# A change to a kernel

A Trainium2 kernel in raw Bass. Each change is traced through the code before it is run; then its result is given, and at the end why.

## The inputs

From the reference program:

~~~python
kernel_name = 'mk_gps_d1_gnn_r8_18a735'
~~~

The reference program's inputs, by name, type and shape:

~~~text
x: float32 [6250, 256]
src: int32 [100000]
dst: int32 [100000]
L0_gnn_W: float32 [256, 256]
L0_gnn_a_src: float32 [8, 32]
L0_gnn_a_dst: float32 [8, 32]
L0_gnn_gamma: float32 [256]
L0_gnn_beta: float32 [256]
L0_mix_w_qkv: float32 [768, 256, 5]
L0_mix_bn_gamma: float32 [768]
L0_mix_bn_beta: float32 [768]
L0_mix_w_dw: float32 [768, 1, 5]
L0_mix_w_pw: float32 [768, 32, 1]
L0_mix_w_res: float32 [256, 512, 1]
L0_mix_b_res: float32 [256]
L0_ffn_attention_mask: float32 [8, 1, 1, 512]
L0_ffn_wr: float32 [256, 1]
L0_ffn_br: float32 [1]
L0_ffn_w1: float32 [256, 1024]
L0_ffn_b1: float32 [1024]
L0_ffn_w2: float32 [1024, 256]
L0_ffn_b2: float32 [256]
~~~

## The kernel

This version passes the check below. Parts that the changes do not touch are left out, as marked.

~~~python
from contextlib import ExitStack
import numpy as np
import concourse.bass as bass
from concourse import mybir
F32 = mybir.dt.float32
I32 = mybir.dt.int32
ALU = mybir.AluOpType
ACT = mybir.ActivationFunctionType
P = 128
N = 6250
D = 256
KD = D // P
E = 100000
# ... lines 14 to 17 left out
NT = -(-N // P)
# ... lines 19 to 21 left out
ET = -(-E // (16 * P)) * 16
EG = 16
NG = ET // EG
VT = ET + NT - 1
VG = VT // EG
# ... lines 27 to 37 left out
assert VT % EG == 0 and VT == 832 and NTP * P == 512 * NB
class Count:
    def __init__(self, sem, per, by=1):
        self.sem, self.per, self.by = sem, per, by
    def wait(self, eng, i, c):
        eng.wait_ge(self.sem, (i * self.per + c) * self.by)
    def wait_before(self, eng, i, c):
        if not (isinstance(i, int) and i == 0):
# ... lines 46 to 48 left out
        self.eng, self.sem, self.base, self.k = eng, sem, 0, 0
# ... lines 50 to 69 left out
def build(nc, A, out):
    with ExitStack() as ctx:
# ... lines 72 to 75 left out
        def dram(name, shape, dt=F32):
            return nc.dram_tensor(name, shape, dt).ap()
# ... lines 78 to 88 left out
        src_sb = sb("src_sb", [P, VT + 2 * EG], I32)
        dst_f = sb("dst_f", [P, VT])
# ... lines 91 to 93 left out
        tau_i = sb("tau_i", [1, NT - 1], I32)
# ... lines 95 to 98 left out
        idx = sb("idx", [P, 4, EG], I32)
        grab = sb("grab", [P, 4, EG, H])
# ... lines 101 to 123 left out
def prologue(nc, ctx, sem, L):
    A, pb, ident, ones, xn, sc = L["A"], L["pb"], L["ident"], L["ones"], L["xn"], L["sc"]
    iota_f, pcol, dst_f, nt_f, nodecol = (L[k] for k in ("iota_f", "pcol", "dst_f", "nt_f", "nodecol"))
# ... lines 127 to 136 left out
    first_i = area.take(ET, dt=I32)
    cmp = area.take(ET)
# ... lines 139 to 160 left out
    with nc.Block() as block:
        @block.sync
        def _(sp):
            for j in range(4):
                sp.dma_start(xn[:, j * XT:(j + 1) * XT, :],
                             A["x"].rearrange("(t p) d -> p t d", p=P)[:, j * XT:(j + 1) * XT, :]).then_inc(x_in[j], 16)
            sp.dma_start(W_sb[:, :, 0:D], A["W"].rearrange("(k p) n -> p k n", p=P)).then_inc(w_in, 16)
            for j, name in enumerate(("a_src", "a_dst")):
                sp.dma_start(a_sb[:, j, :], A[name].to_broadcast([P, D])).then_inc(w_in, 16)
            sp.dma_start(first_i, A["first"].to_broadcast([P, ET])).then_inc(edge_in, 16)
            sp.dma_start(dst_i, A["dst_cols"]).then_inc(edge_in, 16)
            sp.dma_start(L["src_sb"][:, :], A["src_cols"]).then_inc(edge_in, 16)
# ... lines 173 to 194 left out
        def _(v):
# ... lines 196 to 241 left out
            ch.do(nc.vector.tensor_scalar(nt_f[:, 0:ET], first_i, float(NT - 1), None, ALU.min))
            ch.step(nc.vector.tensor_copy(nt_f[:, ET:VT], iota_f[:, 1:NT]))
            ch.step(nc.vector.tensor_copy(dst_f[:, :], dst_i))
            ch.do(nc.vector.tensor_scalar(pcol[:, 1:2], pcol[:, 0:1], 1.0, None, ALU.add))
            ch.do(nc.vector.tensor_scalar(cmp, nt_f[:, 0:ET], pcol[:, 1:2], None, ALU.is_lt))
# ... lines 247 to 252 left out
            ch.step(nc.vector.tensor_copy(L["tau_i"][0:1, :], tau_f[0:1, :]))
            ch.do(nc.vector.tensor_scalar(nodecol[:, :], nt_f[:, :], float(P), pcol[:, 0:1], ALU.mult, ALU.add))
            ch.do(nc.vector.tensor_tensor(nodecol[:, ET:VT], nodecol[:, ET:VT], L["never"][:, :], ALU.add))
# ... lines 256 to 317 left out
class Mix:
# ... lines 319 to 334 left out
        self.sp = area.take(4, 512)
# ... lines 336 to 363 left out
        self.order = (2, 3, 0, 1, 4, 5)
# ... lines 365 to 368 left out
    def loads(self, sp):
        A = self.L["A"]
        sp.dma_start(self.wq, A["w_qkv"].rearrange("(k p) c -> p k c", p=P)).then_inc(self.w_in, 16)
        sp.dma_start(self.wres, A["w_res"].rearrange("(k p) c -> p k c", p=P)).then_inc(self.w_in, 16)
        sp.dma_start(self.brow, A["b_res"].to_broadcast([P, D])).then_inc(self.w_in, 16)
        for j, name in enumerate(("bn_gamma", "bn_beta", "w_dw")):
            sp.dma_start(self.bn[:, j, :], A[name]).then_inc(self.w_in, 16)
        sp.wait_ge(self.pw_zero, 2)
        for b in range(4):
            sp.dma_start(self.pwbd[32 * b:32 * b + 32, :, 32 * b:32 * b + 32],
                         A["w_pw"][32 * b:32 * b + 32]).then_inc(self.pw_in, 16)
# ... lines 380 to 469 left out
    def pe_start(self, pe):
        mm, pb, ones = self.nc.tensor.matmul, self.pb, self.ones
        def colsum(i, us=(0, 1)):
            for u in us:
                self.h_ready.wait(pe, i, u + 1)
                first = isinstance(i, int) and i == 0 and u == 0
# ... lines 476 to 483 left out
        def gram(i, us=(0, 1)):
            for u in us:
                self.hc_ready.wait(pe, i, u + 1)
                first = isinstance(i, int) and i == 0 and u == 0
# ... lines 488 to 635 left out
    def dve(self, ch, i, q):
        v, pb, rt = self.nc.vector, self.pb, self.rt
        rs = self.sc[:, 1, :]
        if q == 0:
            self.fx_stored.wait_before(v, i, 1)
            self.fx_sq.wait_before(v, i, 4)
            v.tensor_tensor(self.hrow, self.xn[:, bass.ds(4 * i, BLK), :],
                            rs[:, bass.ds(4 * i, BLK)].unsqueeze(2).to_broadcast([P, BLK, D]), ALU.mult)\
# ... lines 644 to 684 left out
            ch.do(v.tensor_tensor(r2, r2, r0, ALU.mult))
            ch.do(v.tensor_scalar(r2, r2, MINN, None, ALU.max))
            ch.step(v.tensor_scalar(r3, r2, CAP, None, ALU.min))
            ch.do(v.reciprocal(r2, r2))
            ch.do(v.tensor_tensor(r3, r3, r2, ALU.mult))
            v.tensor_tensor(r3, r3, r0, ALU.mult).then_inc(self.f_ready.sem, 1)
            self.fT.wait(v, i, 1)
            v.tensor_copy(self.fcol, pb[5][:, ::P]).then_inc(self.fT_out.sem, 1)
            self.fT_out.wait(v, i, 1)
            for j in range(BLK):
                self.res.wait(v, i, 2 * (j // 2) + 2)
                v.scalar_tensor_tensor(self.hrow[:, j, :], pb[2 + j // 2][:, (j % 2) * D:(j % 2 + 1) * D],
                                       self.fcol[:, j:j + 1], self.brow, ALU.mult, ALU.add).then_inc(self.res_out.sem, 1)
    def rest(self, fn, eng, i, groups):
        for q in range(len(groups), 4):
            fn(eng, i, q)
def edges_and_mix(nc, ctx, sem, L):
    A, pb, ident, ones, xn, sc = L["A"], L["pb"], L["ident"], L["ones"], L["xn"], L["sc"]
    iota_f, dst_f, nt_f, nodecol, E_all = (L[k] for k in ("iota_f", "dst_f", "nt_f", "nodecol", "E_all"))
    src_sb, idx, grab, sde, r1, r2, r3 = (L[k] for k in ("src_sb", "idx", "grab", "sde", "r1", "r2", "r3"))
    sat_d, et_d, tau_i = L["sat_d"], L["et_d"], L["tau_i"]
    TA = NB
    NX = NT - 1
    small = L["Area"](L["r4"])
    dstb = small.take(EG * P, dt=I32)
    st = small.take(EG, P)
    edge_pre = small.take(2, EG * H)
    satb = small.take(2, EG * H)
    cols = small.take(16)
    same = r1[:, 0:CH + 1]
    tmp = r1[:, CH + 8:2 * CH + 8]
    dstx = r2[:, 0:CH + 2].bitcast(I32)
    pre = r2[:, 0:CH]
    score = r3[:, 0:CH]
    PR = 4
    TB = VT // (4 * PR)
    rows = r3[:, CH:CH + 4 * PR * TAB].rearrange("p (q e d) -> p q e d", q=4, e=PR)
    acc = r1[:, 0:NT * TAB].rearrange("p (t d) -> p t d", d=TAB)
    S = L["r4"][:, 0:2 * PR * P].rearrange("p (u e n) -> p u e n", u=2, e=PR)
    msg = L["r4"][:, 2 * PR * P:2 * PR * (P + TAB)].rearrange("p (u e d) -> p u e d", u=2, e=PR)
    etb = L["r4"][:, 0:1024].rearrange("p (u t e) -> p u t e", u=2, t=4)
    carry = L["r4"][:, 1024:2048].rearrange("p (j e) -> p j e", e=P)
    idx_in = [Count(sem(f"idx_in{q}"), 1, 16) for q in range(4)]
    grabbed = [Count(sem(f"grabbed{q}"), EG, 16) for q in range(4)]
    copied = [Count(sem(f"copied{q}"), 1, 16) for q in range(4)]
    gate = sem("gate")
    dst_in = Count(sem("dst_in"), 4, 16)
    st_built = Count(sem("st_built"), 4)
    sde_ready = Count(sem("sde_ready"), 4)
    sde_used = Count(sem("sde_used"), 4)
    score_ready = Count(sem("score_ready"), 4)
    scT_ready = Count(sem("scT_ready"), 4)
    scT_out = Count(sem("scT_out"), 4)
    sat_stored = [Count(sem(f"sat_stored{u}"), 2, 16) for u in range(2)]
    x_dst_in, x_cols_in = [sem(f"x_dst_in{j}") for j in range(3)], sem("x_cols_in")
    x_built, x_sde, x_used = sem("x_built"), sem("x_sde"), sem("x_used")
    dve2 = sem("dve2")
    dst_chunks_in, sat_in = sem("dst_chunks_in"), sem("sat_in")
    r2_free = sem("r2_free")
    diag_ready, diag_sum = sem("diag_ready"), sem("diag_sum")
    shifted, weighed, et_out = sem("shifted"), sem("weighed"), sem("et_out")
    et_in = [Count(sem(f"et_in{u}"), 1, 64) for u in range(2)]
    etT_ready, etT_out = Count(sem("etT_ready"), 2), Count(sem("etT_out"), 2)
    e_extra = sem("e_extra")
    bidx_in = [Count(sem(f"bidx_in{q}"), 1, 16) for q in range(4)]
    row_in = [Count(sem(f"row_in{q}"), PR, 16) for q in range(4)]
    msg_ready = Count(sem("msg_ready"), 4)
    summed = Count(sem("summed"), 4)
    added = Count(sem("added"), 4 * PR)
    acc_zero = sem("acc_zero")
    mixed = sem("mixed")
    MIX = Mix(nc, sem, L)
    PER_TURN = MIX.DVE_STEPS + 4
    def groups(i):
        return range(4) if not isinstance(i, int) or i < TA - 1 else range(NG - 4 * (TA - 1))
    def all_turns(eng, body):
        body(0)
        with eng.Fori(1, TA - 1) as i:
            body(i)
        body(TA - 1)
# ... lines 765 to 800 stand in the diff
                sp.dma_start(idx[:, q, 0:PR], src_sb[:, q * PR:(q + 1) * PR]).then_inc(bidx_in[q].sem, 16)
            sp.wait_ge(r2_free, 1)
            for h in range(H):
                sp.dma_start(dstx[16 * h:16 * (h + 1), :], A["dst_chunks"]).then_inc(dst_chunks_in, 16)
            for u in range(2):
                sp.wait_ge(sat_stored[u].sem, 16 * (NG + 1) // 2)
            sp.wait_ge(mixed, 1)
            sp.dma_start(score, sat_d.rearrange("h t e -> (h t e)").rearrange("(p f) -> p f", p=P)).then_inc(sat_in, 16)
            W4 = CH // 4
            for k in range(4):
                sp.wait_ge(weighed, k + 1)
                sp.dma_start(et_d.rearrange("h t e -> (h t e)").rearrange("(p f) -> p f", p=P)[:, k * W4:(k + 1) * W4],
                             score[:, k * W4:(k + 1) * W4]).then_inc(et_out, 16)
            sp.wait_ge(et_out, 64)
            for i in range(TA):
                u = i % 2
                if i > 1:
                    sp.wait_ge(etT_ready.sem, i - 1)
                for k in groups(i):
                    g = 4 * i + k
                    sp.dma_start(etb[:, u, k, :], et_d[:, g * EG:(g + 1) * EG, :].rearrange("h t e -> t h e"))\
                        .then_inc(et_in[u].sem, 16)
            sp.wait_ge(etT_out.sem, TA)
            for n in range(NX):
                t = sp.value_load(tau_i[0:1, n:n + 1], min_val=0, max_val=ET - 1)
                sp.dma_start(E_all[:, ET + n:ET + n + 1, :], E_all[:, bass.ds(t, 1), :]).then_inc(e_extra, 16)
            def second(i):
                for q in range(4):
                    msg_ready.wait(sp, i, q + 1)
                    if not (isinstance(i, int) and i == TB - 1):
                        sp.dma_start(idx[:, q, 0:PR], src_sb[:, bass.ds(((i + 1) * 4 + q) * PR, PR)])\
                            .then_inc(bidx_in[q].sem, 16)
            second(0)
            with sp.Fori(1, TB - 1) as i:
                second(i)
        @block.gpsimd
        def _(g_):
            MIX.pool_start()
            def body(i):
                for q in groups(i):
                    idx_in[q].wait(g_, i, 1)
                    g_.sem_inc(gate, 1)
                    for e in range(EG):
                        g_.indirect_dma_start(out=grab[:, q, e, :], out_offset=None, in_=L["ssrc_d"],
                                              in_offset=bass.IndirectOffsetOnAxis(ap=idx[:, q, e:e + 1], axis=0))\
                            .then_inc(grabbed[q].sem, 16)
            all_turns(g_, body)
            g_.wait_ge(mixed, 1)
            def second(i):
                for q in range(4):
                    bidx_in[q].wait(g_, i, 1)
                    g_.sem_inc(gate, 1)
                    for e in range(PR):
                        g_.indirect_dma_start(out=rows[:, q, e, :], out_offset=None, in_=L["table_d"],
                                              in_offset=bass.IndirectOffsetOnAxis(ap=idx[:, q, e:e + 1], axis=0))\
                            .then_inc(row_in[q].sem, 16)
            turns(g_, TB, second)
        @block.vector
        def _(v):
            ch = Chain(v, dve2)
            ch.do(nc.vector.memset(r2[:, :], 0.0))
            for j in range(3):
                v.wait_ge(x_dst_in[j], 16 * EG)
                nc.vector.tensor_tensor(st[:, :, :], dstb.rearrange("p (t e) -> p t e", e=P),
                                        nodecol[:, ET + j * EG:ET + (j + 1) * EG].unsqueeze(2).to_broadcast([P, EG, P]),
                                        ALU.is_equal).then_inc(x_built, 1)
                v.wait_ge(x_sde, j + 1)
                for e in range(EG):
                    n = j * EG + e
                    t = v.value_load(tau_i[0:1, n:n + 1], min_val=0, max_val=ET - 1)
                    ch.do(nc.vector.tensor_tensor(sde[:, bass.ds(t, 1), :], sde[:, bass.ds(t, 1), :],
                                                  pb[6][:, e * H:(e + 1) * H].rearrange("p (o h) -> p o h", o=1), ALU.add))
                v.sem_inc(x_used, 1)
            v.wait_ge(x_cols_in, 2 * 16 * NX)
            ch.do(nc.vector.scalar_tensor_tensor(dst_f[:, :], nt_f[:, :], -float(P), dst_f[:, :], ALU.mult, ALU.add))
            ch.do(nc.vector.tensor_tensor(dst_f[:, ET:VT], dst_f[:, ET:VT], L["never"][:, :], ALU.subtract))
            MIX.dve_start(ch)
            ch.loop()
            def body(i):
                ch.turn(i, PER_TURN)
                for q in groups(i):
                    u, g = q % 2, 4 * i + q
                    dst_in.wait(v, i, q + 1)
                    nc.vector.tensor_tensor(st[:, :, :], dstb.rearrange("p (t e) -> p t e", e=P),
                                            nodecol[:, bass.ds(g * EG, EG)].unsqueeze(2).to_broadcast([P, EG, P]),
                                            ALU.is_equal).then_inc(st_built.sem, 1)
# ... lines 887 to 894 left out
                    nc.vector.tensor_tensor(ep, E_all[:, bass.ds(g * EG, EG), :].rearrange("p t h -> p (t h)"),
                                            pb[6][:, u * P:(u + 1) * P], ALU.add).then_inc(sde_used.sem, 1)
                    sde_used.wait(v, i, q + 1)
                    ch.do(nc.vector.tensor_tensor(ep, ep, sde[:, bass.ds(g * EG, EG), :].rearrange("p t h -> p (t h)"),
# ... lines 899 to 905 left out
            v.wait_ge(score_ready.sem, NG)
# ... lines 907 to 911 left out
            ch.do(nc.vector.tensor_scalar(same, same, -BIG, None, ALU.mult))
            col = lambda j: cols[:, j:j + 1]
            ch.step(nc.vector.tensor_tensor(col(0), dstx[:, CH:CH + 1], dstx[:, 0:1], ALU.not_equal))
            ch.do(nc.vector.tensor_tensor(col(1), dstx[:, CH + 1:CH + 2], dstx[:, 1:2], ALU.not_equal))
            ch.do(nc.vector.tensor_scalar(cols[:, 0:2], cols[:, 0:2], -BIG, None, ALU.mult))
            v.wait_ge(sat_in, 16)
            fwd_neg, bwd_neg = same[:, 0:CH], same[:, 1:CH + 1]
            def across(k, own, chain, edge, back):
                for j, c in enumerate((own, chain, edge)):
                    ch.step(nc.vector.tensor_scalar(carry[:, j, :], ident[:, :], c, None, ALU.mult))
                ch.done()
                v.sem_inc(diag_ready, 1)
                v.wait_ge(diag_sum, k + 1)
                ch.do(nc.vector.tensor_copy(carry[:, 0:3, :], pb[5][:, 0:3 * P].rearrange("p (j e) -> p j e", e=P)))
                o, c, d, w, r = (carry[:, j, :] for j in range(5))
                ch.do(nc.vector.memset(r, -BIG))
                if back:
                    ch.do(nc.vector.tensor_tensor_scan(w[:, ::-1], c[:, ::-1], o[:, ::-1], -BIG, ALU.add, ALU.max))
                    ch.do(nc.vector.tensor_tensor(r[:, 0:P - 1], w[:, 1:P], d[:, 0:P - 1], ALU.add))
                else:
                    ch.do(nc.vector.tensor_tensor_scan(w, c, o, -BIG, ALU.add, ALU.max))
                    ch.do(nc.vector.tensor_tensor(r[:, 1:P], w[:, 0:P - 1], d[:, 1:P], ALU.add))
                ch.do(nc.vector.tensor_tensor(r, r, ident[:, :], ALU.mult))
                ch.do(nc.vector.reduce_sum(col(4 + k), r, mybir.AxisListType.X))
                ch.do(nc.vector.tensor_scalar(col(4 + k), col(4 + k), -BIG, None, ALU.max))
            ch.do(nc.vector.tensor_tensor_scan(pre, fwd_neg, score, -BIG, ALU.add, ALU.max))
            across(0, pre[:, CH - 1:CH], col(0), same[:, 0:1], False)
            ch.do(nc.vector.tensor_tensor_scan(pre, fwd_neg, score, col(4), ALU.add, ALU.max))
            ch.do(nc.vector.tensor_tensor_scan(tmp[:, ::-1], bwd_neg[:, ::-1], pre[:, ::-1], -BIG, ALU.add, ALU.max))
            across(1, tmp[:, 0:1], col(1), same[:, CH:CH + 1], True)
            ch.do(nc.vector.tensor_tensor_scan(tmp[:, ::-1], bwd_neg[:, ::-1], pre[:, ::-1], col(5), ALU.add, ALU.max))
            W4 = CH // 4
            for k in range(4):
                c = slice(k * W4, (k + 1) * W4)
                nc.vector.tensor_tensor(score[:, c], score[:, c], tmp[:, c], ALU.subtract).then_inc(shifted, 1)
            v.wait_ge(shifted, 4)
            nc.vector.memset(r1[:, 0:T2 * TAB], 0.0).then_inc(acc_zero, 1)
            for i in range(TA):
                u = i % 2
                v.wait_ge(etT_ready.sem, i + 1)
                w = 512 if i < TA - 1 else P * len(groups(i))
                nc.vector.tensor_copy(E_all[:, i * 64:i * 64 + w // H, :].rearrange("p t h -> p (t h)"),
                                      pb[6 + u][:, 0:w]).then_inc(etT_out.sem, 1)
            v.wait_ge(etT_out.sem, TA)
            v.wait_ge(acc_zero, 1)
            v.wait_ge(e_extra, 16 * NX)
            def add(i, q):
                nt4 = v.value_load(L["nt_pack"][0:1, bass.ds(i * 4 + q, 1)], min_val=0, max_val=NT ** 4 - 1)
                summed.wait(v, i, q + 1)
                for e in range(PR):
                    c = q * PR + e
                    nt = v.snap(nt4 % NT)
                    if e < PR - 1:
                        nt4 = v.snap(nt4 // NT)
                    if c:
                        added.wait(v, i, c)
                    else:
                        added.wait_before(v, i, 4 * PR)
                    a = acc[:, bass.ds(nt, 1), :]
                    nc.vector.tensor_tensor(a, a, pb[PR * (q % 2) + e][:, 0:TAB].rearrange("p (o d) -> p o d", o=1),
                                            ALU.add).then_inc(added.sem, 1)
            def second(i):
                for q in range(4):
                    u, t = q % 2, bass.ds((i * 4 + q) * PR, PR)
                    row_in[q].wait(v, i, PR)
                    if q >= 2:
                        summed.wait(v, i, q - 1)
                    else:
                        summed.wait_before(v, i, q + 3)
                    nc.vector.tensor_tensor(S[:, u, :, :], iota_f[:, :].unsqueeze(1).to_broadcast([P, PR, P]),
                                            dst_f[:, t].unsqueeze(2).to_broadcast([P, PR, P]), ALU.is_equal)
                    nc.vector.tensor_tensor(msg[:, u, :, :].rearrange("p e (h r) -> p (e h) r", r=ROW),
                                            rows[:, q, :, :].rearrange("p e (h r) -> p (e h) r", r=ROW),
                                            E_all[:, t, :].rearrange("p t h -> p (t h)").unsqueeze(2)
                                            .to_broadcast([P, PR * H, ROW]), ALU.mult).then_inc(msg_ready.sem, 1)
                    if q:
                        add(i, q - 1)
                    elif not (isinstance(i, int) and i == 0):
                        add(i - 1, 3)
            turns(v, TB, second)
# ... lines 992 to 1001 stand in the diff
                        sat_stored[u].wait_before(s, i, 2)
                    else:
                        sat_stored[u].wait(s, i, 1)
                    nc.scalar.activation(satb[:, u, :], pb[7][:, u * P:(u + 1) * P], ACT.Copy).then_inc(scT_out.sem, 1)
                    scT_out.wait(s, i, q + 1)
                    s.dma_start(sat_d[:, bass.ds(g * EG, EG), :].rearrange("h t e -> t h e"),
                                satb[:, u, :]).then_inc(sat_stored[u].sem, 16)
            all_turns(s, body)
            s.dma_start(sat_d[:, ET:VT, :], A["zeros"]).then_inc(sat_stored[1].sem, 16)
            MIX.rest(MIX.act, s, TA - 1, groups(TA - 1))
            s.wait_ge(MIX.fx_stored.sem, 16 * NB)
            s.wait_ge(MIX.fx_sq.sem, 4 * NB)
            s.sem_inc(mixed, 1)
            for k in range(4):
                W4 = CH // 4
                s.wait_ge(shifted, k + 1)
                nc.scalar.activation(score[:, k * W4:(k + 1) * W4], score[:, k * W4:(k + 1) * W4], ACT.Exp)\
                    .then_inc(weighed, 1)
        @block.tensor
        def _(pe):
            for j in range(3):
                pe.wait_ge(x_built, j + 1)
                if j:
                    pe.wait_ge(x_used, j)
                for e in range(EG):
                    ins = nc.tensor.matmul(pb[6][:, e * H:(e + 1) * H], st[:, e, :], L["sd_nodes"][:, j * EG + e + 1, :],
                                           start=True, stop=True)
                ins.then_inc(x_sde, 1)
            pe.wait_ge(x_used, 3)
            MIX.pe_start(pe)
            def body(i):
                for q in groups(i):
                    u, g = q % 2, 4 * i + q
                    nts = []
                    for k in range(4):
                        t4 = pe.value_load(L["nt_pack"][0:1, bass.ds(g * 4 + k, 1)], min_val=0, max_val=NT ** 4 - 1)
                        for e in range(4):
                            nts.append(pe.snap(t4 % NT))
                            if e < 3:
                                t4 = pe.snap(t4 // NT)
                    st_built.wait(pe, i, q + 1)
                    if q:
                        sde_used.wait(pe, i, q)
                    else:
                        sde_used.wait_before(pe, i, 4)
                    for e in range(EG):
                        ins = nc.tensor.matmul(pb[6][:, u * P + e * H:u * P + (e + 1) * H], st[:, e, :],
                                               L["sd_nodes"][:, bass.ds(nts[e], 1), :], start=True, stop=True)
                    ins.then_inc(sde_ready.sem, 1)
                    MIX.pe(pe, i, q)
                    score_ready.wait(pe, i, q + 1)
                    if q:
                        scT_out.wait(pe, i, q)
                    else:
                        scT_out.wait_before(pe, i, 4)
                    nc.tensor.transpose(pb[7][:, u * P:(u + 1) * P], edge_pre[:, u, :], ident[:, :])\
                        .then_inc(scT_ready.sem, 1)
            all_turns(pe, body)
            MIX.rest(MIX.pe, pe, TA - 1, groups(TA - 1))
            for k in range(2):
                pe.wait_ge(diag_ready, k + 1)
                for j in range(3):
                    ins = nc.tensor.matmul(pb[5][:, j * P:(j + 1) * P], ones[:, :], carry[:, j, :], start=True, stop=True)
                ins.then_inc(diag_sum, 1)
            for i in range(TA):
                u = i % 2
                pe.wait_ge(et_in[u].sem, 64 * (i // 2) + 16 * len(groups(i)))
                if i > 1:
                    pe.wait_ge(etT_out.sem, i - 1)
                for k in groups(i):
                    ins = nc.tensor.transpose(pb[6 + u][:, k * P:(k + 1) * P], etb[:, u, k, :], ident[:, :])
                ins.then_inc(etT_ready.sem, 1)
            def second(i):
                for q in range(4):
                    u = q % 2
                    msg_ready.wait(pe, i, q + 1)
                    if q >= 2:
                        added.wait(pe, i, (q - 1) * PR)
                    else:
                        added.wait_before(pe, i, (q + 3) * PR)
# ... lines 1082 to 1090 left out
def combine_and_ffn(nc, ctx, sem, L, out):
    A, pb, ident, ones, sc = L["A"], L["pb"], L["ident"], L["ones"], L["sc"]
# ... lines 1093 to 1135 left out
    def pairs(i):
        return (0, 1) if not isinstance(i, int) or i < FT else (0,)
# ... lines 1138 to 1142 left out
    def tiles(i):
        return range(BLK) if not isinstance(i, int) or i < NFB - 1 else range(T2 - BLK * (NFB - 1))
# ... lines 1145 to 1156 left out
    with nc.Block() as block:
        @block.sync
        def _(sp):
# ... lines 1160 to 1165 left out
            sp.dma_start(w1, A["w1"].rearrange("(k p) n -> p k n", p=P)).then_inc(w_in, 16)
            sp.dma_start(w2, A["w2"].rearrange("(k p) n -> p k n", p=P)).then_inc(w_in, 16)
            for dst, name, n in ((grow, "gamma", D), (brow, "beta", D), (wrow, "wr", D), (b2row, "b2", D), (br, "br", 1)):
                sp.dma_start(dst, A[name].to_broadcast([P, n])).then_inc(w_in, 16)
            sp.dma_start(b1, A["b1"]).then_inc(w_in, 16)
            sp.wait_ge(c1_used.sem, PAIRS)
            def c2(i):
                for u in pairs(i):
                    c2_used.wait_before(sp, i, u + 1)
                    sp.dma_start(xb[:, u, :], A["x"].rearrange("(t p) d -> p t d", p=P)[:, bass.ds(4 * i + 2 * u, 2), :])\
# ... lines 1176 to 1196 left out
        def _(v_):
# ... lines 1198 to 1212 left out
            def c1(i):
                ch.turn(i, 4)
                for u in pairs(i):
                    a = acc[:, t4(i, u), :]
                    ch.do(v.tensor_tensor(wk[:, u, :].rearrange("p (t h d) -> p t h d", h=H, d=HD),
                                          a.rearrange("p t (h r) -> p t h r", r=ROW)[:, :, :, 0:HD],
                                          rec[:, t4(i, u), :].unsqueeze(3).to_broadcast([P, 2, H, HD]), ALU.mult))
# ... lines 1220 to 1234 left out
            def c2(i):
                ch.turn(i, 16)
                for u in pairs(i):
# ... lines 1238 to 1243 left out
                    ch.do(v.tensor_tensor(w, w, grow.unsqueeze(1).to_broadcast([P, 2, D]), ALU.mult))
                    ch.do(v.tensor_tensor(w, w, brow.unsqueeze(1).to_broadcast([P, 2, D]), ALU.add))
# ... lines 1246 to 1270 left out
            def c3(i):
                ch.turn(i, 4)
                for u in pairs(i):
# ... lines 1274 to 1279 left out
                    ch.do(v.tensor_tensor(two(wk[:, u, :]), xn2[:, tt, :], wrow.unsqueeze(1).to_broadcast([P, 2, D]), ALU.mult))
# ... lines 1281 to 1309 left out
            def search(keys, half):
                ch.do(v.memset(base, 0.0))
                for r in range(4):
                    step = float(16 ** (3 - r))
                    ch.do(v.tensor_scalar(cand, digits, step, base, ALU.mult, ALU.add))
                    ch.do(v.tensor_tensor(cmp, keys.unsqueeze(1).to_broadcast([P, 15, T2]),
                                          cand.unsqueeze(2).to_broadcast([P, 15, T2]), ALU.is_ge))
# ... lines 1317 to 1359 left out
        def _(s):
# ... lines 1361 to 1381 left out
            def ffn(i):
# ... lines 1383 to 1388 left out
                if not (isinstance(i, int) and i == NFB - 1):
# ... lines 1390 to 1400 left out
        def _(pe):
# ... lines 1402 to 1409 left out
            def ffn(i):
# ... lines 1411 to 1420 left out
                if not (isinstance(i, int) and i == NFB - 1):
# ... lines 1422 to 1439 left out
def kernel(x, src, dst, L0_gnn_W, L0_gnn_a_src, L0_gnn_a_dst, L0_gnn_gamma, L0_gnn_beta, L0_mix_w_qkv,
# ... lines 1441 to 1448 left out
    src_pad = np.zeros((VT + 2 * EG) * P, np.int32)
# ... lines 1450 to 1459 left out
    arrays = {
# ... lines 1461 to 1463 left out
        "dst_flat": arr(dst_main.reshape(1, VT * P)),
        "dst_chunks": arr(chunks),
        "first": arr(dst_main.reshape(VT, P)[:ET, 0].reshape(1, ET)),
# ... lines 1467 to 1484 left out
        "zeros": np.zeros((H, VT - ET, P), np.float32),
    }
    nc = bacc.Bacc("TRN2", target_bir_lowering=False, num_devices=1)
    A = {}
    for name, a in arrays.items():
        A[name] = nc.dram_tensor(name, a.shape, mybir.dt.from_np(a.dtype), kind="ExternalInput").ap()
    out = nc.dram_tensor("out", [T2 * P, D], F32, kind="ExternalOutput").ap()
    build(nc, A, out)
    r = run_bass_kernel_spmd(nc, [arrays], core_ids=[0])
    return np.asarray(r.results[0]["out"])[:N]
~~~

## The check

Each version is built for the chip and then run in the instruction-level simulator with its race detector on. The run must end, and the outputs must be finite and agree with the reference within bounds. A version can fail by a data race, a semaphore race, a deadlock, NaN or inf, wrong values, a read of memory that it has not written, or a refusal by the build. The simulator fills memory that was never written with NaN and refuses most reads of bytes that still belong to an earlier tile. The race detector takes semaphore waits and drains, with what follows from them, as order. Queue order serves between TensorE's matmuls and transposes, except in the row-tile case below; on another engine it does not order a compute instruction's write after an earlier compute instruction's read, whatever the distance. It also counts as data races, when nothing orders them, two engines on one PSUM bank and 32-partition quadrant, reads included; two matmuls from different row tiles of one tiling mode into one bank and quadrant; and two Pool instructions in which different Q7 cores both read or both write the same 16 partitions, the cores being counted from each operand's start partition. A wait on an engine's compute instruction covers its earlier compute instructions. Most reads of SBUF or PSUM bytes last written under another tensor's name are refused, padding included.

## Change 1, to the kernel above

~~~diff
--- before.py
+++ after.py
@@ -765,36 +765,18 @@
     with nc.Block() as block:
         @block.sync
         def _(sp):
-            def extra(j):
-                sp.dma_start(idx[:, j, :], src_sb[:, j * EG:(j + 1) * EG]).then_inc(idx_in[j].sem, 16)
+            for q in range(4):
+                sp.dma_start(idx[:, q, :], src_sb[:, q * EG:(q + 1) * EG]).then_inc(idx_in[q].sem, 16)
             MIX.loads(sp)
-            for q in range(4):
-                extra(q)
-            for j in range(3):
-                if j:
-                    sp.wait_ge(x_built, j)
-                for e in range(EG):
-                    n = j * EG + e
-                    t = sp.value_load(tau_i[0:1, n:n + 1], min_val=0, max_val=ET - 1)
-                    sp.dma_start(dstb[:, e * P:(e + 1) * P],
-                                 A["dst_flat"][:, bass.ds(t * P, P)].to_broadcast([P, P])).then_inc(x_dst_in[j], 16)
-                    sp.dma_start(src_sb[:, ET + n:ET + n + 1], src_sb[:, bass.ds(t, 1)]).then_inc(x_cols_in, 16)
-                    sp.dma_start(dst_f[:, ET + n:ET + n + 1], dst_f[:, bass.ds(t, 1)]).then_inc(x_cols_in, 16)
-            sp.wait_ge(x_built, 3)
-            sp.dma_start(dstb, A["dst_flat"][:, 0:EG * P].to_broadcast([P, EG * P])).then_inc(dst_in.sem, 16)
-            sp.wait_ge(x_cols_in, 2 * 16 * NX)
             def body(i):
                 for q in groups(i):
                     g = 4 * i + q
-                    if not (isinstance(g, int) and g == NG - 1):
-                        st_built.wait(sp, i, q + 1)
-                        sp.dma_start(dstb, A["dst_flat"][:, bass.ds((g + 1) * EG * P, EG * P)]
-                                     .to_broadcast([P, EG * P])).then_inc(dst_in.sem, 16)
                     grabbed[q].wait(sp, i, EG)
                     sp.dma_start(E_all[:, bass.ds(g * EG, EG), :], grab[:, q, :, :]).then_inc(copied[q].sem, 16)
                     copied[q].wait(sp, i, 1)
                     sp.dma_start(idx[:, q, :], src_sb[:, bass.ds((g + 4) * EG, EG)]).then_inc(idx_in[q].sem, 16)
             all_turns(sp, body)
+            sp.wait_ge(x_cols_in, 2 * 16 * NX)
             for q in range(4):
                 idx_in[q].wait(sp, TA if q < 1 else TA - 1, 1)
             for q in range(4):
@@ -992,10 +974,26 @@
             add(TB - 1, 3)
         @block.scalar
         def _(s):
+            for j in range(3):
+                if j:
+                    s.wait_ge(x_built, j)
+                for e in range(EG):
+                    n = j * EG + e
+                    t = s.value_load(tau_i[0:1, n:n + 1], min_val=0, max_val=ET - 1)
+                    s.dma_start(dstb[:, e * P:(e + 1) * P],
+                                A["dst_flat"][:, bass.ds(t * P, P)].to_broadcast([P, P])).then_inc(x_dst_in[j], 16)
+                    s.dma_start(src_sb[:, ET + n:ET + n + 1], src_sb[:, bass.ds(t, 1)]).then_inc(x_cols_in, 16)
+                    s.dma_start(dst_f[:, ET + n:ET + n + 1], dst_f[:, bass.ds(t, 1)]).then_inc(x_cols_in, 16)
+            s.wait_ge(x_built, 3)
+            s.dma_start(dstb, A["dst_flat"][:, 0:EG * P].to_broadcast([P, EG * P])).then_inc(dst_in.sem, 16)
             MIX.act_start(s)
             def body(i):
                 for q in groups(i):
                     u, g = q % 2, 4 * i + q
+                    if not (isinstance(g, int) and g == NG - 1):
+                        st_built.wait(s, i, q + 1)
+                        s.dma_start(dstb, A["dst_flat"][:, bass.ds((g + 1) * EG * P, EG * P)]
+                                    .to_broadcast([P, EG * P])).then_inc(dst_in.sem, 16)
                     MIX.act(s, i, q)
                     scT_ready.wait(s, i, q + 1)
                     if q < 2:
~~~

### Trace

1. The hunks in order.
 - Hunk 1, sync: the four `idx` preloads move ahead of `MIX.loads(sp)`. Sync loses the extra-slot block (`dstb`, `src_sb`, `dst_f`, with `x_dst_in`, `x_cols_in`, `x_built`), the first `dstb` load (`dst_in`), and in `body` the `st_built` wait and next `dstb` load. `sp.wait_ge(x_cols_in, 2 * 16 * NX)` moves from before `all_turns(sp, body)` to after it.
 - Hunk 2, scalar: the same extra-slot block and first `dstb` load come before `MIX.act_start(s)`. The `st_built` wait and next `dstb` load come before `MIX.act(s, i, q)`.

2. Constants. N = 6250 gives NT = 49 and NX = 48. ET = ceil(100000 / 2048) * 16 = 784, NG = 49, VT = 832. The assertion `NTP * P == 512 * NB` gives NTP = 4 NB. The last turn takes `range(NG - 4 * (TA - 1))`; with TA = NB = 13 that is `range(1)`, which agrees with the `TA if q < 1 else TA - 1` waits. `src_sb` has 832 + 32 = 864 columns.

3. Are the early `idx` preloads sound? They read `src_sb` columns 0..63, which the prologue's block loads. The extra-slot DMAs write columns 784..831 only, so there is no overlap. The target `idx[:, q, :]` has no earlier reader in the printed lines. Each `idx_in[q]` gets one increment of 16 before the Pool waits for it. This closes on the disjoint columns.

4. Extra phase on scalar. For j = 0 it issues 16 loads of `dstb`, each adding 16 to `x_dst_in[0]`; vector waits for `16 * EG` = 256, then builds `st` and increments `x_built`. Scalar waits for `x_built` 1 before j = 1 overwrites `dstb`, and for 2 before j = 2. The waits travelled with the block. `tau_i` is written in the prologue. The vector's own `v.wait_ge(x_cols_in, 2 * 16 * NX)` = 1536 matches 48 * 2 * 16, and guards its use of `dst_f`. DMA from scalar is HWDGE, and the copies neither cast nor accumulate, so the operands are legal. `src_sb[:, t]` with t at most 783 is read while sync also reads those columns, which is read against read.

5. Main `dstb` stream on scalar. The first load follows `s.wait_ge(x_built, 3)`. In turn 0, q = 0 waits for `st_built` 1 and loads group 1, making `dst_in` 32; vector waits for `dst_in` 16 * (q + 1). A middle trip, i = 5, q = 2 (g = 22): the wait is for `st_built` 23, then group 23 is loaded. The last trip, i = 12, q = 0, has g = 48 as an int and skips. Each load follows the previous one's consumer, which waited for its full increment. No two `dst_in` loads are in flight, so the Trainium skill's warning about two DMAs sharing one semaphore does not apply. This closes on `st_built.wait(s, i, q + 1)`.

6. Could scalar and vector now block each other? Scalar at group g waits for `st_built` g + 1. Vector first finishes its group g - 1 work, whose scalar partners run in scalar's group g - 1, and then needs `dst_in` for group g, issued by scalar in group g - 1 before its `MIX.act`. PE's transpose needs `score_ready` from vector, and its result goes to scalar after `MIX.act`. No cycle shows in the printed lines. Whether `MIX.dve` of group g - 1 needs `MIX.act` of group g lies in omitted lines. `MIX.act_start` now runs after the extra phase, which needs only vector and PE instructions printed before `dve_start` and `pe_start`. `sp.wait_ge(self.pw_zero, 2)` no longer precedes anything that the extra phase needs.

7. Sync's loop without its `st_built` wait. Its waits are now `grabbed[q].wait(sp, i, EG)` and `copied[q].wait(sp, i, 1)`. The Pool's partner waits are `idx_in[q].wait(g_, i, 1)`, with `pool_start` before the loop. So sync and Pool feed one another and need nothing printed from vector or scalar. `E_all` writes go to a distinct group each, so running ahead does not overwrite a group the vector still needs. `grab` is reread only after `copied`, since the next `idx` load follows that wait.

8. What does the loop read from `src_sb` at its far end? `sp.dma_start(idx[:, q, :], src_sb[:, bass.ds((g + 4) * EG, EG)])`:
 - i = 0, q = 0: columns 64..79.
 - i = 5, q = 2 (g = 22): columns 416..431.
 - i = 11, q = 0 (g = 44): columns 768..783, the last ordinary ones.
 - i = 11, q = 1 (g = 45): columns 784..799.
 - g = 46 and 47: columns 800..815 and 816..831.
 - g = 48: columns 832..847, which are padding.
 Columns 784..831 are exactly those written by `s.dma_start(src_sb[:, ET + n:ET + n + 1], src_sb[:, bass.ds(t, 1)])` for n = 0..47.

9. Is anything between that write and the g = 45 read? The write's own completion semaphore is `x_cols_in`. Its printed waiters are vector, and sync after `all_turns(sp, body)`, which is later than the reads. The sync loop's chain runs idx DMA, Pool gather, `E_all` copy, next idx DMA; no link waits for vector or scalar. `g_.sem_inc(gate, 1)` is an increment and orders nothing for the Pool. In the earlier version sync waited for 1536 before the loop. The issuing queues differ (scalar and sync), and the Trainium skill says that DMAs are not ordered by queue or engine in any case; only the completion semaphore orders them.

10. Could `pool_start` hide an order? Its lines are left out. In the earlier text `MIX.loads(sp)`, with its `pw_zero` wait, stood before the extra-slot DMAs, so what produces `pw_zero` could not await them. Nothing printed gives the Pool a wait for `x_cols_in`, and that semaphore is made outside `Mix`.

11. Do the racing bytes reach a result? The columns loaded for g + 4 = 49..51 are never gathered in the first loop, because turn 12 has q = 0 only, and `idx[:, q, 0:PR]` is reloaded later. Those later `src_sb` reads follow the moved wait. The values would be right; the unordered write and read of `src_sb` remain.

12. Weighing. The extra phase, the `dstb` stream and the preloads close. The fault is the late `x_cols_in` wait: scalar-queue DMA writes of `src_sb[:, 784:832]` and sync-queue DMA reads at g = 45..47 have no order. Although about 45 groups separate them in time, elapsed time is not an order for the detector. The forecast is a data race on `src_sb`.

Verdict before the run: it fails with a data race (chance of passing: 6 in 100).

### Result

The version failed with a data race.

~~~text
RaceCondition: Single-core race (core 0)
READ(src_sb) without proper synchronization with prior op WRITE(src_sb) that updates x_cols_in to 16, but this READ only waited on x_cols_in >= 0. Both are SDMA packets (numbered per (queue, engine) ring, over the whole run, in the order their producers registered them): prior is packets on HWDGE queue of Activation (qActDynamicHW) engines 0,1,2,3,4,5,6,7,8,9,10,11,12,13,14,15 (#1 on engine 0); current is packets on HWDGE queue of SP (qSPDynamicHW) engines 0,1,2,3,4,5,6,7,8,9,10,11,12,13,14,15 (#220 on engine 0): different DMA queues, and nothing but a waited semaphore orders packets across qu [cut]
Prior Instruction I-4529 : ACT DMACopy out=[dt.int32@src_sb_set+784:[[864, 128], [1, 1]]] in=[dt.int32@src_sb_set:R[Activation_tmp_4527][[864, 128], [1, 1]]] queue=qActDynamicHW mode=Copy oob_is_err=True cce_op=AluOpType.bypass single_packet=False ant_dge_precooked=False  update:S[x_cols_in]+=16
Current Instruction I-659 :  SP DMACopy out=[dt.int32@idx_set+16:[[64, 128], [1, 16]]] in=[dt.int32@src_sb_set:R[SP_tmp_657][[864, 128], [1, 16]]] queue=qSPDynamicHW mode=Copy oob_is_err=True cce_op=AluOpType.bypass single_packet=False ant_dge_precooked=False  update:S[idx_in1]+=16
~~~

## Trying a fix

Steps 8 and 9 found it: I-4529 writes `src_sb` column 784 and adds to `x_cols_in`; I-659, the q = 1 load at g = 45, reads it having waited for 0. The message is cut. Sync must wait for 1536 before its loop; later reads are then covered too.

~~~diff
--- before.py
+++ after.py
@@ -776,6 +776,6 @@
                     copied[q].wait(sp, i, 1)
                     sp.dma_start(idx[:, q, :], src_sb[:, bass.ds((g + 4) * EG, EG)]).then_inc(idx_in[q].sem, 16)
+            sp.wait_ge(x_cols_in, 2 * 16 * NX)
             all_turns(sp, body)
-            sp.wait_ge(x_cols_in, 2 * 16 * NX)
             for q in range(4):
                 idx_in[q].wait(sp, TA if q < 1 else TA - 1, 1)
~~~

The count 1536 is all 96 column copies, so every loop read of `src_sb` follows them. Scalar issues those copies before `MIX.act_start(s)` and needs only vector's `x_built`, which needs PE but not sync's loop, so the wait ends. The preloads and the `dstb` stream stay moved. The remaining risk is a deadlock between scalar's `st_built` wait and left-out `MIX.act` partners, which the race may have hidden. Chance of passing: 85 in 100.

The patched version passed the check.

The run confirms that the wait before the loop orders the reported pair; the patched version was not run on a chip. The run shows no deadlock in the simulator. "Sync must wait for 1536 before its loop" is too strong: a wait ahead of turn 11's q = 1 read would do. So the patch cures the fault with more order than needed, and gives up overlap of sync's earlier turns with the extra-slot phase.

## Why change 1 failed

Only a waited completion semaphore orders a DMA on the scalar queue and one on the sync queue; the message and the Trainium skill's DMA page both give this rule. Before the change, the wait ahead of the loop protected the reads.

By the code, a chip would not be harmed by this pair (not run). Groups 49 to 51 go into `idx` slots 1 to 3, the last turn gathers only q = 0, and the second phase reloads the `PR` columns that it uses. So by the code the patch changes no output; it removes an unordered pair that the check counts.

The trace in hindsight. Steps 8 and 9 decided it. Step 8 holds, and so does the missing order that step 9 finds, but its "in any case" is too strong: within one ring, a later packet's write comes after an earlier packet's read. That order does not help here, where a read follows a write and the queues differ. The message also settles the doubt of step 10 about the omitted `pool_start`: no order reached the read through it. Step 6 left the relation between `MIX.dve` and `MIX.act` open on omitted lines; the patched version keeps the scalar queue's new work and ran to its end, so the simulator met no deadlock there. Step 11, that the racing columns reach no result, follows from the code; no run of the failing version shows it. The trace named no second fault, and the patched version's run met none.

To carry over. When a wait on DMA completions is moved past a loop that prefetches ahead, compute the prefetch's farthest columns, here `(g + 4) * EG` at g = 45 to 48, and check that every read that reaches the bytes those DMAs write is still ordered after them, by that wait or by another.
